# A change to a kernel

A Trainium2 kernel in Tile for eight cores. Each change is traced through the code before it is run; then its result is given, and at the end why.

## The reference

~~~python
import numpy as np
import jax
import jax.numpy as jnp
def _softmax(x, axis=-1):
    return jax.nn.softmax(x, axis=axis)
def _gelu(x):
    return jax.nn.gelu(x, approximate=True)
def _silu(x):
    return jax.nn.silu(x)
def _sigmoid(x):
    return jax.nn.sigmoid(x)
def _layernorm(x, axis=-1, eps=1e-05):
    m = jnp.mean(x, axis=axis, keepdims=True)
    v = jnp.var(x, axis=axis, keepdims=True)
    return (x - m) / jnp.sqrt(v + eps)
def _scatter_add(tgt, idx, src, axis=0):
    return tgt.at[idx].add(src)
def _segment_sum(src, seg, n):
    return jax.ops.segment_sum(src, seg, n)
kernel_name = 'mk_seq_preln_d1_jaxref_r8_f909ba'
def setup_float32(seed: int=0):
    np.random.seed(seed)
    _w = jnp.asarray
    def _L0_attn_setup():
        import jax, jax.numpy as jnp
        import numpy as np
        D_MODEL = 128
        N_HEADS = 16
        D_K = D_MODEL // N_HEADS
        B, S = (4, 256)
        key = jax.random.key(0)
        ks = jax.random.split(key, 9)
        sc = 1.0 / np.sqrt(D_MODEL)
        return {'x': jax.random.normal(ks[0], (B, S, D_MODEL), dtype=jnp.float32), 'Wq': jax.random.normal(ks[1], (D_MODEL, D_MODEL), dtype=jnp.float32) * sc, 'bq': jax.random.normal(ks[2], (D_MODEL,), dtype=jnp.float32) * 0.02, 'Wk': jax.random.normal(ks[3], (D_MODEL, D_MODEL), dtype=jnp.float32) * sc, 'bk': jax.random.normal(ks[4], (D_MODEL,), dtype=jnp.float32) * 0.02, 'Wv': jax.random.normal(ks[5], (D_MODEL, D_MODEL), dtype=jnp.float32) * sc, 'bv': jax.random.normal(ks[6], (D_MODEL,), dtype=jnp.float32) * 0.02, 'Wo': jax.random.normal(ks[7], (D_MODEL, D_MODEL), dtype=jnp.float32) * sc, 'bo': jax.random.normal(ks[8], (D_MODEL,), dtype=jnp.float32) * 0.02}
    _L0_attn_in = _L0_attn_setup()
    def _L0_ffn_setup():
        import jax, jax.numpy as jnp
        import numpy as np
        B, S, D, F, E = (8, 128, 128, 512, 8)
        EPS = 1e-05
        key = jax.random.key(0)
        ks = jax.random.split(key, 4)
        s = 0.02
        return {'input_features': jax.random.normal(ks[0], (B, S, D), jnp.float32), 'centroids': jax.random.normal(ks[1], (E, D), jnp.float32) * 0.1, 'ln_g': jnp.ones((E, D), jnp.float32), 'ln_b': jnp.zeros((E, D), jnp.float32), 'w1': jax.random.normal(ks[2], (E, D, F), jnp.float32) * s, 'b1': jnp.zeros((E, F), jnp.float32), 'w2': jax.random.normal(ks[3], (E, F, D), jnp.float32) * s, 'b2': jnp.zeros((E, D), jnp.float32)}
    _L0_ffn_in = _L0_ffn_setup()
    _d = {'L0_attn_x': _L0_attn_in['x'], 'L0_attn_Wq': _L0_attn_in['Wq'], 'L0_attn_bq': _L0_attn_in['bq'], 'L0_attn_Wk': _L0_attn_in['Wk'], 'L0_attn_bk': _L0_attn_in['bk'], 'L0_attn_Wv': _L0_attn_in['Wv'], 'L0_attn_bv': _L0_attn_in['bv'], 'L0_attn_Wo': _L0_attn_in['Wo'], 'L0_attn_bo': _L0_attn_in['bo'], 'L0_ffn_centroids': _L0_ffn_in['centroids'], 'L0_ffn_ln_g': _L0_ffn_in['ln_g'], 'L0_ffn_ln_b': _L0_ffn_in['ln_b'], 'L0_ffn_w1': _L0_ffn_in['w1'], 'L0_ffn_b1': _L0_ffn_in['b1'], 'L0_ffn_w2': _L0_ffn_in['w2'], 'L0_ffn_b2': _L0_ffn_in['b2']}
    _x0 = _d['L0_attn_x']
    _d['L0_attn_x'] = jax.random.normal(jax.random.fold_in(jax.random.key(0), 1), (4, 1024, 128), dtype=_x0.dtype)
    del _x0
    return _d
def reference_float32(L0_attn_x, L0_attn_Wq, L0_attn_bq, L0_attn_Wk, L0_attn_bk, L0_attn_Wv, L0_attn_bv, L0_attn_Wo, L0_attn_bo, L0_ffn_centroids, L0_ffn_ln_g, L0_ffn_ln_b, L0_ffn_w1, L0_ffn_b1, L0_ffn_w2, L0_ffn_b2):
    def _L0_attn_ref(x, Wq, bq, Wk, bk, Wv, bv, Wo, bo):
        import jax, jax.numpy as jnp
        import numpy as np
        D_MODEL = 128
        N_HEADS = 16
        D_K = D_MODEL // N_HEADS
        B, S = (4, 256)
        b, s, _ = x.shape
        q = (x @ Wq + bq).reshape(b, s, N_HEADS, D_K).transpose(0, 2, 1, 3)
        k = (x @ Wk + bk).reshape(b, s, N_HEADS, D_K).transpose(0, 2, 1, 3)
        v = (x @ Wv + bv).reshape(b, s, N_HEADS, D_K).transpose(0, 2, 1, 3)
        scores = jnp.einsum('bhqd,bhkd->bhqk', q, k) / jnp.sqrt(jnp.float32(D_K))
        attn = jax.nn.softmax(scores, axis=-1)
        out = jnp.einsum('bhqk,bhkd->bhqd', attn, v)
        out = out.transpose(0, 2, 1, 3).reshape(b, s, D_MODEL)
        return out @ Wo + bo
    def _L0_ffn_ref(input_features, centroids, ln_g, ln_b, w1, b1, w2, b2):
        import jax, jax.numpy as jnp
        import numpy as np
        B, S, D, F, E = (8, 128, 128, 512, 8)
        EPS = 1e-05
        x = input_features.reshape(-1, D)
        aff = jax.lax.stop_gradient(x @ centroids.T)
        eid = jnp.argmax(aff, axis=-1)
        alpha = jax.nn.sigmoid(jnp.sum(x * centroids[eid], axis=-1, keepdims=True))
        mu = jnp.mean(x, axis=-1, keepdims=True)
        var = jnp.mean((x - mu) ** 2, axis=-1, keepdims=True)
        xn = (x - mu) * jax.lax.rsqrt(var + EPS)
        xln = xn * ln_g[eid] + ln_b[eid]
        onehot = jax.nn.one_hot(eid, E, dtype=x.dtype)
        ffn = jnp.zeros_like(x)
        for e in range(E):
            h = jax.nn.relu(xln @ w1[e] + b1[e])
            ffn = ffn + onehot[:, e:e + 1] * (h @ w2[e] + b2[e])
        out = x + alpha * ffn
        return out.reshape(input_features.shape)
    x = L0_attn_x
    x = x + _L0_attn_ref(_layernorm(x, axis=-1), L0_attn_Wq, L0_attn_bq, L0_attn_Wk, L0_attn_bk, L0_attn_Wv, L0_attn_bv, L0_attn_Wo, L0_attn_bo)
    x = x + _L0_ffn_ref(_layernorm(x, axis=-1), L0_ffn_centroids, L0_ffn_ln_g, L0_ffn_ln_b, L0_ffn_w1, L0_ffn_b1, L0_ffn_w2, L0_ffn_b2)
    return x
_drawn_inputs = setup_float32
def setup_float32(seed=0):
    import zlib
    import numpy as np
    out = dict(_drawn_inputs(seed))
    spreads = {'L0_ffn_ln_g': (1.0, 0.6),
     'L0_ffn_ln_b': (0.0, 2.0),
     'L0_ffn_b1': (0.0, 0.638),
     'L0_ffn_b2': (0.0, 0.1)}
    factors = {'L0_attn_bq': 21.886, 'L0_attn_bk': 64.0}
    for name, (base, spread) in spreads.items():
        noise = np.random.default_rng([zlib.crc32(name.encode()), seed]).standard_normal(out[name].shape)
        drawn = base * np.exp(spread * noise) if base else spread * noise
        out[name] = jnp.asarray(drawn.astype(out[name].dtype))
    for name, factor in factors.items():
        out[name] = (out[name] * factor).astype(out[name].dtype)
    return out
def setup_inputs():
    return {k: jnp.asarray(v).astype(jnp.bfloat16) for k, v in setup_float32(0).items()}
def reference(**inputs):
    out = reference_float32(**{k: v.astype(jnp.float32) for k, v in inputs.items()})
    return jax.tree.map(lambda v: v.astype(jnp.bfloat16), out)
~~~

## The kernel

This version passes the check below. Lines that stand in the diff are not repeated here, as marked.

~~~python
import math
from concourse import mybir
import concourse.bass as bass
from concourse.masks import make_identity
F32 = mybir.dt.float32
BF = mybir.dt.bfloat16
AF = mybir.ActivationFunctionType
OP = mybir.AluOpType
# ... lines 9 to 14 stand in the diff
    nc = tc.nc
    out = outs[0]
# ... lines 17 to 159 stand in the diff
                        QT[32 * j:32 * j + 32, g, t * 128:(t + 1) * 128],
                        start=True, stop=True,
                    )
            ps = []
            for s in ss:
# ... lines 165 to 202 stand in the diff
                def s_w(e=e):
                    ps = msp.tile([128, 512], F32, tag="m", name="w1ps")
                    nc.tensor.matmul(ps[:], mln[:, e, :], w1[:, e, :], start=True, stop=False)
                    nc.tensor.matmul(ps[:], selc[:, e, :], b1r[:], start=False, stop=True)
                    nc.vector.tensor_copy(w1p[:, e, :], ps[:])
                yield s_w
        every = [cst.tile([128, 8, 128], BF, name=f"every{t}") for t in range(4)]
        mine = [cst.tile([128, 128], BF, name=f"mine{t}") for t in range(4)]
        class Post:
            def __init__(self, t, cc, tail=False):
                self.t, self.cc, self.tail = t, cc, tail
            def ps(self, shape, dt, name):
                if self.tail:
                    return scp.tile(shape, dt, tag="s", name=name)
                return msp.tile(shape, dt, tag="m", name=name)
            def outp(self):
                t = self.t
                ps = self.ps([128, 128], F32, "ops")
# ... lines 221 to 227 stand in the diff
                nc.vector.bn_aggr(m2[:], s6[:])
                ve = wk.tile([128, 2], F32, tag="ve", name="ve")
                nc.vector.tensor_scalar(ve[:, 0:1], m2[:, 1:2], EPS, None, op0=OP.add)
                nc.vector.tensor_scalar(ve[:, 1:2], m2[:, 1:2], 1.0 + EPS, EPS * EPS, op0=OP.mult, op1=OP.add)
                r2 = wk.tile([128, 2], F32, tag="r2", name="r2")
                if self.tail:
                    lv = wk.tile([128, 2], F32, tag="lv", name="lv")
                    nc.scalar.activation(lv[:], ve[:], AF.Ln)
                    nc.scalar.activation(r2[:], lv[:], AF.Exp, scale=-0.5)
                else:
                    nc.gpsimd.tensor_tensor(r2[:], ve[:], mhalf[:, 0:2], op=OP.pow)
# ... lines 239 to 245 stand in the diff
                nc.gpsimd.tensor_scalar(xs[:], x1[:], m2[:, 0:1], r2[:, 0:1], op0=OP.subtract, op1=OP.mult)
                nc.gpsimd.tensor_add(xs[:], xs[:], x1[:])
                self.xn, self.xs, self.rho, self.xb = xn, xs, rho, xb
            def tr(self):
                ps = self.ps([128, 128], F32, "xnps")
                nc.tensor.transpose(ps[:], self.xn[:], identf[:])
# ... lines 252 to 257 stand in the diff
                nc.tensor.matmul(ps[:], self.xnf[:], gT[:, 64:72], start=True, stop=True)
                af = wk.tile([128, 8], F32, tag="af", name="af")
                nc.vector.tensor_copy(af[:], ps[:])
                m8 = wk.tile([128, 8], F32, tag="m8", name="m8")
                i8 = wk.tile([128, 8], mybir.dt.uint32, tag="i8", name="i8")
                nc.vector.max_with_indices(out_max=m8[:], out_indices=i8[:], in_=af[:])
                i0 = wk.tile([128, 1], F32, tag="i0", name="i0")
                nc.vector.tensor_copy(i0[:], i8[:, 0:1])
# ... lines 266 to 274 stand in the diff
                ez = wk.tile([128, 1], F32, tag="ez", name="ez")
                nc.scalar.activation(ez[:], z[:], AF.Exp, scale=-1.0)
                nc.vector.tensor_scalar(ez[:], ez[:], 1.0, None, op0=OP.add)
                nc.vector.reciprocal(ez[:], ez[:])
# ... lines 279 to 284 stand in the diff
                nc.gpsimd.tensor_add(bt[:, 0:2, :], bt[:, 0:2, :], bt[:, 2:4, :])
                nc.gpsimd.tensor_add(bt[:, 0, :], bt[:, 0, :], bt[:, 1, :])
                nc.gpsimd.tensor_add(self.xs[:], self.xs[:], bt[:, 0, :])
            def xm(self, q):
                if q == 0:
                    self.xmt = wk.tile([128, NE, 128], BF, tag="xm", name="xm")
                    self.ht = wk.tile([128, 4, 128], BF, tag="ht", name="ht")
                ps = self.ps([128, 4, 128], F32, "xmps")
                nc.tensor.matmul(ps[:], self.xb[:], self.dm[:, 4 * q:4 * q + 4, :], start=True, stop=True)
                nc.vector.tensor_copy(self.xmt[:, 4 * q:4 * q + 4, :], ps[:])
            def h(self, f):
                ps = self.ps([128, 128], F32, "hps")
                for e in range(NE):
                    nc.tensor.matmul(ps[:], w1p[:, e, f * 128:(f + 1) * 128], self.xmt[:, e, :], start=(e == 0), stop=(e == NE - 1))
                nc.vector.tensor_scalar(self.ht[:, f, :], ps[:], 0.0, None, op0=OP.max)
            def y(self, q):
                ps = self.ps([128, 2, 128], F32, "yps")
                for f in range(4):
                    nc.tensor.matmul(ps[:], self.ht[:, f, :], w2[:, f, 2 * q:2 * q + 2, :], start=(f == 0), stop=(f == 3))
                self.comb(ps, 2 * q)
            def comb(self, ps, e0):
                for i in range(2):
                    e = e0 + i
# ... lines 308 to 319 stand in the diff
                    for f in range(4):
                        nc.tensor.matmul(ps[:, f, :], w1p[:, e, f * 128:(f + 1) * 128], xbt[:], start=True, stop=True)
                    ht = wk.tile([128, 4, 128], BF, tag=f"hd{e}", name="hd")
                    if e % 2 == 0:
                        nc.scalar.activation(ht[:], ps[:], AF.Relu)
                    else:
                        nc.vector.tensor_scalar(ht[:], ps[:], 0.0, None, op0=OP.max)
# ... lines 327 to 392 stand in the diff
~~~

## The check

Each version is built for the chip and then run in the instruction-level simulator with its race detector on. The run must end, and the outputs must be finite and agree with the reference within bounds. A version can fail by a data race, a semaphore race, a deadlock, NaN or inf, wrong values, a read of memory that it has not written, or a refusal by the build. The simulator fills memory that was never written with NaN and refuses most reads of bytes that still belong to an earlier tile. Tile gives a tile its slot at its first write; tiles of one tag take their slots in the order in which the code first writes them, while other ready work may be reordered; a deadlock over slots is found when the kernel is built.

## Change 1, to the kernel above

~~~diff
--- before.py
+++ after.py
@@ -9,6 +9,7 @@
 ET = mybir.EngineType
 EPS = 1e-5
 NE = 8
+ONES2 = 1.001945495605469
 def input_shard_spec():
     return {"L0_attn_x": (("core_a", "core_b"), None, None)}
 def kernel(tc, ins, outs):
@@ -17,143 +18,184 @@
     x_in = ins["L0_attn_x"]
     with (
         tc.sbuf_pool(name="cst", bufs=1) as cst,
-        tc.sbuf_pool(name="pp", bufs=8) as pp,
+        tc.sbuf_pool(name="pp", bufs=14) as pp,
         tc.sbuf_pool(name="wk", bufs=2) as wk,
         tc.psum_pool(name="sc", bufs=3) as scp,
-        tc.psum_pool(name="pv", bufs=1) as pvp,
-        tc.psum_pool(name="ms", bufs=1) as msp,
+        tc.psum_pool(name="ms", bufs=2) as msp,
     ):
-        pid = nc.sync.partition_id()
-        half = pid % 2
-        xt = cst.tile([128, 8, 128], BF, name="xt")
-        wraw = {n: cst.tile([128, 128], BF, name="raw" + n) for n in ("Wq", "Wk", "Wv")}
-        brow = cst.tile([1, 2, 16, 32], BF, name="brow")
-        nc.vector.memset(brow[:], 0.0)
-        nc.vector.memset(brow[:, 1, :, 8:9], 1.0)
-        for n in ("Wk", "Wq"):
-            nc.scalar.dma_start(out=wraw[n][:], in_=ins["L0_attn_" + n][:, :])
-        nc.scalar.dma_start(out=brow[:, 1, :, 0:8], in_=ins["L0_attn_bk"][:].rearrange("(o h d) -> o h d", o=1, d=8))
-        nc.scalar.dma_start(out=brow[:, 0, :, 0:8], in_=ins["L0_attn_bq"][:].rearrange("(o h d) -> o h d", o=1, d=8))
-        nc.scalar.dma_start(out=wraw["Wv"][:], in_=ins["L0_attn_Wv"][:, :])
-        bvb = cst.tile([128, 16, 8], BF, name="bvb")
-        nc.scalar.dma_start(out=bvb[:].rearrange("p h d -> p (h d)"), in_=ins["L0_attn_bv"][:].partition_broadcast(128))
-        nc.sync.dma_start(out=xt[:, 0:4, :], in_=x_in[0, bass.ds(half * 512, 512), :].rearrange("(p t) d -> p t d", t=4))
-        nc.sync.dma_start(out=xt[:, 4:8, :], in_=x_in[0, bass.ds(512 - half * 512, 512), :].rearrange("(p t) d -> p t d", t=4))
-        nc.scalar.preload_act_table_set("natural_log_exp_and_others")
-        wqp = cst.tile([128, 16, 32], BF, name="wqp")
-        wkp = cst.tile([128, 16, 32], BF, name="wkp")
-        nc.vector.memset(wkp[:].bitcast(F32), 0.0)
-        nc.vector.memset(wqp[:].bitcast(F32), 0.0)
-        epst = cst.tile([128, 1], F32, name="epst")
-        nc.vector.memset(epst[:], EPS)
-        mhalf = cst.tile([128, 4], F32, name="mhalf")
-        nc.gpsimd.memset(mhalf[:], -0.5)
-        one1 = cst.tile([1, 1], BF, name="one1")
-        nc.vector.memset(one1[:], 1.0)
-        ident = cst.tile([128, 128], BF, name="ident")
-        make_identity(nc, ident[:])
-        vaug = cst.tile([128, 8, 16, 32], BF, name="vaug")
-        nc.gpsimd.memset(vaug[:], 1.0)
-        wop = cst.tile([128, 4, 128], BF, name="wop")
-        nc.gpsimd.memset(wop[:], 0.0)
-        gbc = cst.tile([128, 128], BF, name="gbc")
-        nc.gpsimd.memset(gbc[:], 0.0)
-        nc.sync.dma_start(out=gbc[0:8, :], in_=ins["L0_ffn_ln_g"][:, :])
-        nc.sync.dma_start(out=gbc[32:40, :], in_=ins["L0_ffn_ln_b"][:, :])
-        nc.sync.dma_start(out=gbc[64:72, :], in_=ins["L0_ffn_centroids"][:, :])
-        b1r = cst.tile([8, 512], BF, name="b1r")
-        nc.sync.dma_start(out=b1r[:], in_=ins["L0_ffn_b1"][:, :])
-        w1 = cst.tile([128, NE, 512], BF, name="w1")
-        w2 = cst.tile([128, 4, NE, 128], BF, name="w2")
-        for e in range(0, NE, 2):
-            nc.sync.dma_start(out=w1[:, e:e + 2, :], in_=ins["L0_ffn_w1"][e:e + 2, :, :].rearrange("e d f -> d e f"))
-        for j in range(4):
-            nc.sync.dma_start(
-                out=wop[32 * j:32 * j + 8, :, :],
-                in_=ins["L0_attn_Wo"][:, :].rearrange("(g j d) m -> j d g m", g=4, j=4)[j],
-            )
-        nc.sync.dma_start(out=wop[8:9, 0, :], in_=ins["L0_attn_bo"][:].rearrange("(o m) -> o m", o=1))
-        b2bc = cst.tile([128, NE, 128], BF, name="b2bc")
-        nc.sync.dma_start(out=b2bc[:].rearrange("p e m -> p (e m)"), in_=ins["L0_ffn_b2"][:, :].rearrange("e m -> (e m)").partition_broadcast(128))
-        for f in range(4):
-            nc.sync.dma_start(out=w2[:, f], in_=ins["L0_ffn_w2"][:, f * 128:(f + 1) * 128, :].rearrange("e f m -> f e m"))
-        iota8 = cst.tile([128, 8], F32, name="iota8")
-        nc.gpsimd.iota(iota8[:], pattern=[[1, 8]], base=0, channel_multiplier=0, allow_small_or_imprecise_dtypes=True)
-        identf = cst.tile([128, 128], F32, name="identf")
-        nc.gpsimd.tensor_copy(identf[:], ident[:])
-        ident3 = cst.tile([128, 128], BF, name="ident3")
-        lastr = cst.tile([128, 1], F32, name="lastr")
-        nc.gpsimd.tensor_copy(lastr[:], ident[:, 127:128])
-        nc.gpsimd.tensor_scalar(ident3[:], ident[:], lastr[:], None, op0=OP.subtract)
-        nc.gpsimd.memset(ident3[:, 127:128], 0.0)
-        selc = cst.tile([8, 8, 128], BF, name="selc")
-        nc.gpsimd.memset(selc[:], 0.0)
-        nc.gpsimd.tensor_copy(selc[:, :, 127:128].rearrange("k e o -> k (e o)"), ident[0:8, 0:8])
-        mln = cst.tile([128, NE, 128], BF, name="mln")
-        w1p = cst.tile([128, NE, 512], BF, name="w1p")
-        gT = cst.tile([128, 72], F32, name="gT")
-        xT = cst.tile([128, 1024], BF, name="xT")
-        QT = cst.tile([128, 4, 512], BF, name="QT")
-        KT = cst.tile([128, 4, 1024], BF, name="KT")
-        bcol = cst.tile([128, 8], F32, name="bcol")
-        xnb = [cst.tile([128, 128], BF, name=f"xnb{i}") for i in range(2)]
-        for i in range(2):
-            nc.gpsimd.memset(xnb[i][:, 127:128], 1.0)
-        st = cst.tile([128, 8, 6], F32, name="st")
-        mv = cst.tile([128, 8, 2], F32, name="mv")
-        rstd = cst.tile([128, 8], F32, name="rstd")
-        xh = cst.tile([128, 8, 128], BF, name="xh")
-        def prep_w(dst, n):
-            nc.vector.tensor_copy(dst[:, :, 0:8], wraw[n][:].rearrange("p (h d) -> p h d", d=8))
-        def ln_half(hf):
-            sl = slice(hf * 4, hf * 4 + 4)
-            for t in range(hf * 4, hf * 4 + 4):
-                nc.vector.bn_stats(st[:, t, :], xt[:, t, :])
-                nc.vector.bn_aggr(mv[:, t, :], st[:, t, :])
-            if hf == 0:
-                nc.scalar.activation(rstd[:, sl], mv[:, sl, 1], AF.Ln, bias=epst[:])
-                nc.scalar.activation(rstd[:, sl], rstd[:, sl], AF.Exp, scale=-0.5)
-            else:
-                nc.gpsimd.tensor_scalar(rstd[:, sl], mv[:, sl, 1], EPS, None, op0=OP.add)
-                nc.gpsimd.tensor_tensor(rstd[:, sl], rstd[:, sl], mhalf[:], op=OP.pow)
-            for t in range(hf * 4, hf * 4 + 4):
-                nc.vector.tensor_scalar(xh[:, t, :], xt[:, t, :], mv[:, t, 0:1], rstd[:, t:t + 1], op0=OP.subtract, op1=OP.mult)
-            if hf == 0:
-                tp = scp.tile([128, 512], BF, tag="s", name="tp")
-            else:
-                tp = msp.tile([128, 512], BF, tag="m", name="tp")
+        C = lambda shape, dt, name: cst.tile(shape, dt, name=name)
+        xt = C([128, 2, 2, 2, 128], BF, "xt")
+        xtf = xt[:].rearrange("p a h i d -> p (a h i) d")
+        xq = C([128, 2, 2, 128], BF, "xq")
+        wraw = {n: C([128, 128], BF, "raw" + n) for n in ("Wq", "Wk", "Wv")}
+        brow = C([1, 2, 16, 32], BF, "brow")
+        bvb = C([128, 16, 8], BF, "bvb")
+        wqp = C([128, 16, 32], BF, "wqp")
+        wkp = C([128, 16, 32], BF, "wkp")
+        epst = C([128, 1], F32, "epst")
+        mhalf = C([128, 4], F32, "mhalf")
+        one1 = C([1, 128], BF, "one1")
+        ident = C([128, 128], BF, "ident")
+        vaug = C([128, 8, 16, 32], BF, "vaug")
+        wop = C([128, 4, 128], BF, "wop")
+        gbc = C([128, 128], BF, "gbc")
+        b1r = C([8, 512], BF, "b1r")
+        w1 = C([128, NE, 512], BF, "w1")
+        w2 = C([128, 4, NE, 128], BF, "w2")
+        b2bc = C([128, NE, 128], BF, "b2bc")
+        iota8 = C([128, 8], F32, "iota8")
+        identf = C([128, 128], F32, "identf")
+        ident3 = C([128, 128], BF, "ident3")
+        lastr = C([128, 1], F32, "lastr")
+        selc = C([8, 8, 128], BF, "selc")
+        mln = C([128, NE, 128], BF, "mln")
+        w1p = C([128, NE, 512], BF, "w1p")
+        gT = C([128, 72], F32, "gT")
+        gTb = C([128, 8], BF, "gTb")
+        xT = C([128, 1024], BF, "xT")
+        QT = C([128, 4, 512], BF, "QT")
+        KT = C([128, 4, 1024], BF, "KT")
+        bcol = C([128, 8], F32, "bcol")
+        xnb = [C([128, 128], BF, f"xnb{i}") for i in range(2)]
+        xbt = C([128, 128], BF, "xbt")
+        st = C([128, 8, 6], F32, "st")
+        mv = C([128, 8, 2], F32, "mv")
+        rstd = C([128, 8], F32, "rstd")
+        nmr = C([128, 8], F32, "nmr")
+        xh = C([128, 8, 128], BF, "xh")
+        with tc.manual_schedule():
+            half_pe = nc.tensor.partition_id() % 2
+            half_pool = nc.gpsimd.partition_id() % 2
+            xv = x_in[0].rearrange("(h p a i) d -> a p h (i d)", h=2, a=2, i=2)
+            for a in range(2):
+                nc.sync.dma_start(out=xt[:, a].rearrange("p h i d -> p h (i d)"), in_=xv[a])
+            for n in ("Wk", "Wq"):
+                nc.scalar.dma_start(out=wraw[n][:], in_=ins["L0_attn_" + n][:, :])
+            nc.scalar.preload_act_table_set("natural_log_exp_and_others")
+            nc.gpsimd.memset(brow[:], 0.0)
+            nc.gpsimd.memset(brow[:, 1, :, 8:9], 1.0)
+            nc.sync.dma_start(out=brow[:, 1, :, 0:8], in_=ins["L0_attn_bk"][:].rearrange("(o h d) -> o h d", o=1, d=8))
+            nc.sync.dma_start(out=brow[:, 0, :, 0:8], in_=ins["L0_attn_bq"][:].rearrange("(o h d) -> o h d", o=1, d=8))
+            nc.sync.dma_start(out=wraw["Wv"][:], in_=ins["L0_attn_Wv"][:, :])
+            nc.sync.dma_start(out=bvb[:].rearrange("p h d -> p (h d)"), in_=ins["L0_attn_bv"][:].partition_broadcast(128))
+            make_identity(nc, ident[:])
+            nc.gpsimd.memset(one1[:], 1.0)
+            nc.gpsimd.memset(gbc[:], 0.0)
+            nc.sync.dma_start(out=gbc[0:8, :], in_=ins["L0_ffn_ln_g"][:, :])
+            nc.sync.dma_start(out=gbc[32:40, :], in_=ins["L0_ffn_ln_b"][:, :])
+            nc.sync.dma_start(out=gbc[64:72, :], in_=ins["L0_ffn_centroids"][:, :])
+            nc.sync.dma_start(out=b1r[:], in_=ins["L0_ffn_b1"][:, :])
+            for e in range(0, NE, 2):
+                nc.sync.dma_start(out=w1[:, e:e + 2, :], in_=ins["L0_ffn_w1"][e:e + 2, :, :].rearrange("e d f -> d e f"))
+            nc.gpsimd.memset(wop[:], 0.0)
+            for j in range(4):
+                nc.sync.dma_start(
+                    out=wop[32 * j:32 * j + 8, :, :],
+                    in_=ins["L0_attn_Wo"][:, :].rearrange("(g j d) m -> j d g m", g=4, j=4)[j],
+                )
+            nc.sync.dma_start(out=wop[8:9, 0, :], in_=ins["L0_attn_bo"][:].rearrange("(o m) -> o m", o=1))
+            nc.sync.dma_start(out=b2bc[:].rearrange("p e m -> p (e m)"), in_=ins["L0_ffn_b2"][:, :].rearrange("e m -> (e m)").partition_broadcast(128))
+            for f in range(4):
+                nc.sync.dma_start(out=w2[:, f], in_=ins["L0_ffn_w2"][:, f * 128:(f + 1) * 128, :].rearrange("e f m -> f e m"))
+            nc.gpsimd.memset(vaug[:].bitcast(F32), ONES2)
+            nc.gpsimd.memset(mhalf[:], -0.5)
+            nc.gpsimd.tensor_copy(lastr[:], ident[:, 127:128])
+            nc.gpsimd.tensor_scalar(ident3[:], ident[:], lastr[:], None, op0=OP.subtract)
+            nc.gpsimd.memset(ident3[:, 127:128], 0.0)
+            nc.gpsimd.memset(selc[:].bitcast(F32), 0.0)
+            nc.gpsimd.tensor_copy(selc[:, :, 127:128].rearrange("k e o -> k (e o)"), ident[0:8, 0:8])
+            nc.gpsimd.tensor_copy(identf[:], ident[:])
+            nc.gpsimd.iota(iota8[:], pattern=[[1, 8]], base=0, channel_multiplier=0, allow_small_or_imprecise_dtypes=True)
+            for i in range(2):
+                nc.gpsimd.memset(xnb[i][:, 127:128], 1.0)
+            nc.gpsimd.tensor_copy(xq[:], xt[:, :, bass.ds(half_pool, 1), :, :].rearrange("p a h i d -> p a (h i) d"))
+            nc.vector.memset(epst[:], EPS)
+            nc.vector.memset(wkp[:].bitcast(F32), 0.0)
+            nc.vector.memset(wqp[:].bitcast(F32), 0.0)
+            nc.vector.memset(xbt[:], 1.0)
+            def prep_w(dst, n):
+                nc.vector.tensor_copy(dst[:, :, 0:8], wraw[n][:].rearrange("p (h d) -> p h d", d=8))
+            def stats(i):
+                nc.vector.bn_stats(st[:, i, :], xtf[:, i, :])
+            def aggr(i):
+                nc.vector.bn_aggr(mv[:, i, :], st[:, i, :])
+            def norm(i):
+                nc.vector.tensor_scalar(xh[:, i, :], xtf[:, i, :], mv[:, i, 0:1], rstd[:, i:i + 1], op0=OP.subtract, op1=OP.mult)
+            bp = msp.tile([128, 8], F32, tag="m", name="bp")
+            for i in range(8):
+                nc.tensor.matmul(bp[:, i:i + 1], brow[:].rearrange("o a h d -> o (a h d)")[:, i * 128:(i + 1) * 128], one1[:, 0:1], start=(i == 0), stop=True, skip_group_check=True)
+            prep_w(wkp, "Wk")
+            stats(0)
+            stats(1)
+            aggr(0)
+            stats(2)
+            aggr(1)
+            stats(3)
+            aggr(2)
+            aggr(3)
+            nc.scalar.activation(rstd[:, 0:4], mv[:, 0:4, 1], AF.Ln, bias=epst[:])
+            nc.scalar.activation(rstd[:, 0:4], rstd[:, 0:4], AF.Exp, scale=-0.5)
+            prep_w(wqp, "Wq")
+            nc.vector.tensor_copy(bcol[:], bp[:])
+            nc.vector.scalar_tensor_tensor(nmr[:, 2:4], mv[:, 2:4, 0], -1.0, rstd[:, 2:4], op0=OP.mult, op1=OP.mult)
+            norm(0)
+            norm(1)
+            for i in (2, 3):
+                nc.scalar.activation(xh[:, i, :], xtf[:, i, :], AF.Identity, scale=rstd[:, i:i + 1], bias=nmr[:, i:i + 1])
+            tp = scp.tile([128, 512], BF, tag="s", name="tp")
             for i in range(4):
-                nc.tensor.transpose(tp[:, i * 128:(i + 1) * 128], xh[:, hf * 4 + i, :], ident[:])
-            nc.vector.tensor_copy(xT[:, hf * 512:(hf + 1) * 512], tp[:])
-        wqf = wqp[:].rearrange("p h d -> p (h d)")
-        wkf = wkp[:].rearrange("p h d -> p (h d)")
-        def evac_bias(dst, src, b, eng):
-            if eng == "act":
-                nc.scalar.activation(dst, src, AF.Identity, bias=b)
-            else:
+                nc.tensor.transpose(tp[:, i * 128:(i + 1) * 128], xh[:, i, :], ident[:])
+            nc.vector.tensor_copy(xT[:, 0:256], tp[:, 0:256])
+            nc.scalar.copy(xT[:, 256:512], tp[:, 256:512])
+            wqf = wqp[:].rearrange("p h d -> p (h d)")
+            wkf = wkp[:].rearrange("p h d -> p (h d)")
+            xTv = xT[:].rearrange("p (a h n) -> p a h n", a=2, h=2)
+            def bias_add(dst, src, b):
                 nc.vector.tensor_scalar(dst, src, b, None, op0=OP.add)
-        def proj_q(g, pool, tag, eng):
-            ps = pool.tile([128, 512], F32, tag=tag, name="qps")
-            nc.tensor.matmul(ps[:], wqf[:, g * 128:(g + 1) * 128], xT[:, 0:512], start=True, stop=True)
-            evac_bias(QT[:, g, :], ps[:], bcol[:, g:g + 1], eng)
-        def proj_k(g, hf, pool, tag, eng):
-            ps = pool.tile([128, 512], F32, tag=tag, name="kps")
-            nc.tensor.matmul(ps[:], wkf[:, g * 128:(g + 1) * 128], xT[:, hf * 512:(hf + 1) * 512], start=True, stop=True)
-            evac_bias(KT[:, g, hf * 512:(hf + 1) * 512], ps[:], bcol[:, 4 + g:5 + g], eng)
-        def proj_v(hf, pool, tag):
-            ps = pool.tile([128, 4, 16, 8], F32, tag=tag, name="vps")
+            kps = scp.tile([128, 512], F32, tag="s", name="kps")
+            nc.tensor.matmul(kps[:], wkf[:, 0:128], xT[:, 0:512], start=True, stop=True)
+            qps = scp.tile([128, 256], F32, tag="s", name="qps")
+            nc.tensor.matmul(qps[:], wqf[:, 0:128], xTv[:, 0, bass.ds(half_pe, 1), :], start=True, stop=True)
+            bias_add(KT[:, 0, 0:256], kps[:, 0:256], bcol[:, 4:5])
+            nc.scalar.activation(KT[:, 0, 256:512], kps[:, 256:512], AF.Identity, bias=bcol[:, 4:5])
+            bias_add(QT[:, 0, 0:256], qps[:], bcol[:, 0:1])
+        def proj_q(g, a):
+            ps = msp.tile([128, 256], F32, tag="m", name="qps")
+            nc.tensor.matmul(ps[:], wqf[:, g * 128:(g + 1) * 128], xTv[:, a, bass.ds(half_pe, 1), :], start=True, stop=True)
+            bias_add(QT[:, g, a * 256:(a + 1) * 256], ps[:], bcol[:, g:g + 1])
+        def proj_k(g, a):
+            ps = msp.tile([128, 512], F32, tag="m", name="kps")
+            nc.tensor.matmul(ps[:], wkf[:, g * 128:(g + 1) * 128], xT[:, a * 512:(a + 1) * 512], start=True, stop=True)
+            bias_add(KT[:, g, a * 512:(a + 1) * 512], ps[:], bcol[:, 4 + g:5 + g])
+        def ln_b():
+            for i in range(4, 8):
+                stats(i)
+                aggr(i)
+            nc.gpsimd.tensor_scalar(rstd[:, 4:8], mv[:, 4:8, 1], EPS, None, op0=OP.add)
+            nc.gpsimd.tensor_tensor(rstd[:, 4:8], rstd[:, 4:8], mhalf[:], op=OP.pow)
+        def ln_c():
+            for i in range(4, 8):
+                norm(i)
+            tp = msp.tile([128, 512], BF, tag="m", name="tp")
             for i in range(4):
-                nc.tensor.matmul(ps[:, i].rearrange("p h d -> p (h d)"), xT[:, (hf * 4 + i) * 128:(hf * 4 + i + 1) * 128], wraw["Wv"][:], start=True, stop=True)
+                nc.tensor.transpose(tp[:, i * 128:(i + 1) * 128], xh[:, 4 + i, :], ident[:])
+            nc.vector.tensor_copy(xT[:, 512:1024], tp[:])
+        def proj_v(a):
+            ps = msp.tile([128, 4, 16, 8], F32, tag="m", name="vps")
+            for i in range(4):
+                nc.tensor.matmul(ps[:, i].rearrange("p h d -> p (h d)"), xT[:, (a * 4 + i) * 128:(a * 4 + i + 1) * 128], wraw["Wv"][:], start=True, stop=True)
             nc.vector.tensor_tensor(
-                vaug[:, hf * 4:hf * 4 + 4, :, 0:8], ps[:],
+                vaug[:, a * 4:a * 4 + 4, :, 0:8], ps[:],
                 bvb[:].unsqueeze(1).to_broadcast([128, 4, 16, 8]), op=OP.add)
         sc_scale = 1.0 / math.sqrt(8.0)
-        def scores(r):
-            t, g, hf = r // 8, (r // 2) % 4, r % 2
+        order = [(0, g, a) for a in range(2) for g in range(4)]
+        order += [(t, g, a) for t in range(1, 4) for g in range(4) for a in range(2)]
+        P = {}
+        def scores(t, g, a):
             ss = [scp.tile([128, 2, 512], F32, tag="s", name="s") for _ in range(2)]
             for u in range(4):
                 for j in range(4):
-                    kt = hf * 4 + u
+                    kt = a * 4 + u
                     nc.tensor.matmul(
                         ss[j // 2][:, j % 2, u * 128:(u + 1) * 128],
                         KT[32 * j:32 * j + 32, g, kt * 128:(kt + 1) * 128],
@@ -165,38 +207,35 @@
                 p = pp.tile([128, 2, 512], BF, tag="p", name="p")
                 nc.scalar.activation(p[:], s[:], AF.Exp, scale=sc_scale)
                 ps.append(p)
-            return ps
-        cur = {}
+            P[(t, g, a)] = ps
         obs = {}
-        def pv(r, ps):
-            t, g, hf = r // 8, (r // 2) % 4, r % 2
-            if hf == 0:
-                cur["o"] = pvp.tile([128, 128], F32, tag="o", name="o")
-            o = cur["o"]
-            for u in range(4):
-                for j in range(4):
-                    nc.tensor.matmul(
-                        o[32 * j:32 * j + 32, :], vaug[:, hf * 4 + u, 4 * g + j, :],
-                        ps[j // 2][:, j % 2, u * 128:(u + 1) * 128],
-                        start=(hf == 0 and u == 0), stop=(hf == 1 and u == 3),
-                    )
-            if hf == 1:
-                ot = wk.tile([128, 4, 32], F32, tag="ot", name="ot")
-                nc.vector.transpose(ot[:].rearrange("p a d -> p (a d)"), o[:])
-                rc = wk.tile([128, 4], F32, tag="rc", name="rc")
-                nc.vector.reciprocal(rc[:], ot[:, :, 8])
-                on = wk.tile([128, 4, 32], BF, tag="on", name="on")
-                nc.vector.tensor_tensor(on[:], ot[:], rc[:].unsqueeze(2).to_broadcast([128, 4, 32]), op=OP.mult)
-                ob = wk.tile([128, 128], BF, tag=f"ob{g}", name="ob")
-                nc.vector.transpose(ob[:], on[:].rearrange("p a d -> p (a d)"))
-                obs[(t, g)] = ob
+        def pv(t, g):
+            o = msp.tile([128, 128], F32, tag="m", name="o")
+            for a in range(2):
+                ps = P.pop((t, g, a))
+                for u in range(4):
+                    for j in range(4):
+                        nc.tensor.matmul(
+                            o[32 * j:32 * j + 32, :], vaug[:, a * 4 + u, 4 * g + j, :],
+                            ps[j // 2][:, j % 2, u * 128:(u + 1) * 128],
+                            start=(a == 0 and u == 0), stop=(a == 1 and u == 3),
+                        )
+            ot = wk.tile([128, 4, 32], F32, tag="ot", name="ot")
+            nc.vector.transpose(ot[:].rearrange("p a d -> p (a d)"), o[:])
+            rc = wk.tile([128, 4], F32, tag="rc", name="rc")
+            nc.vector.reciprocal(rc[:], ot[:, :, 8])
+            on = wk.tile([128, 4, 32], BF, tag="on", name="on")
+            nc.vector.tensor_tensor(on[:], ot[:], rc[:].unsqueeze(2).to_broadcast([128, 4, 32]), op=OP.mult)
+            ob = wk.tile([128, 128], BF, tag=f"ob{g}", name="ob")
+            nc.vector.transpose(ob[:], on[:].rearrange("p a d -> p (a d)"))
+            obs[(t, g)] = ob
         def setup_slices():
             def s_gbc():
                 ps = msp.tile([128, 128], BF, tag="m", name="gps")
                 nc.tensor.transpose(ps[:], gbc[:], ident[:])
                 nc.vector.tensor_copy(gT[:], ps[:, 0:72])
-                for e in range(NE):
-                    nc.gpsimd.tensor_scalar(mln[:, e, :], ident3[:], gT[:, e:e + 1], None, op0=OP.mult)
+                nc.vector.tensor_copy(gTb[:], ps[:, 0:8])
+                nc.gpsimd.tensor_tensor(mln[:], ident3[:].unsqueeze(1).to_broadcast([128, NE, 128]), gTb[:].unsqueeze(2).to_broadcast([128, NE, 128]), op=OP.mult)
                 nc.gpsimd.tensor_copy(mln[:, :, 127:128].rearrange("p e o -> p (e o)"), gT[:, 32:40])
             yield s_gbc
             for e in range(NE):
@@ -221,7 +260,7 @@
                 for g in range(4):
                     nc.tensor.matmul(ps[:], obs[(t, g)][:], wop[:, g, :], start=(g == 0), stop=(g == 3))
                 x1 = wk.tile([128, 128], F32, tag="x1", name="x1")
-                nc.vector.tensor_tensor(x1[:], ps[:], xt[:, t, :], op=OP.add)
+                nc.vector.tensor_tensor(x1[:], ps[:], xq[:, t // 2, t % 2, :], op=OP.add)
                 s6 = wk.tile([128, 6], F32, tag="s6", name="s6")
                 nc.vector.bn_stats(s6[:], x1[:])
                 m2 = wk.tile([128, 2], F32, tag="m2", name="m2")
@@ -239,7 +278,8 @@
                 xn = wk.tile([128, 128], F32, tag="xn", name="xn")
                 nc.vector.tensor_scalar(xn[:], x1[:], m2[:, 0:1], r2[:, 1:2], op0=OP.subtract, op1=OP.mult)
                 xb = xnb[t % 2]
-                nc.gpsimd.tensor_copy(xb[:, 0:127], xn[:, 0:127])
+                if not self.tail:
+                    nc.gpsimd.tensor_copy(xb[:, 0:127], xn[:, 0:127])
                 rho = wk.tile([128, 1], F32, tag="rho", name="rho")
                 nc.vector.scalar_tensor_tensor(rho[:], ve[:, 1:2], r2[:, 0:1], r2[:, 1:2], op0=OP.mult, op1=OP.mult)
                 xs = wk.tile([128, 128], F32, tag="xs", name="xs")
@@ -252,6 +292,8 @@
                 xnf = wk.tile([128, 128], F32, tag="xnf", name="xnf")
                 nc.vector.tensor_copy(xnf[:], ps[:])
                 self.xnf = xnf
+                if self.tail:
+                    nc.scalar.copy(xbt[0:127, :], ps[0:127, :])
             def route(self):
                 t = self.t
                 ps = self.ps([128, 8], F32, "afps")
@@ -266,9 +308,10 @@
                 oh = wk.tile([128, 8], F32, tag="oh", name="oh")
                 nc.vector.tensor_scalar(oh[:], iota8[:], i0[:], None, op0=OP.is_equal)
                 if not self.tail:
+                    ohb = wk.tile([128, 8], BF, tag="ohb", name="ohb")
+                    nc.vector.tensor_copy(ohb[:], oh[:])
                     dm = wk.tile([128, NE, 128], BF, tag="dm", name="dm")
-                    for e in range(NE):
-                        nc.gpsimd.tensor_scalar(dm[:, e, :], ident[:], oh[:, e:e + 1], None, op0=OP.mult)
+                    nc.vector.tensor_tensor(dm[:], ident[:].unsqueeze(1).to_broadcast([128, NE, 128]), ohb[:].unsqueeze(2).to_broadcast([128, NE, 128]), op=OP.mult)
                     self.dm = dm
                 z = wk.tile([128, 1], F32, tag="z", name="z")
                 nc.vector.tensor_scalar(z[:], m8[:, 0:1], self.rho[:], -80.0, op0=OP.mult, op1=OP.max)
@@ -279,6 +322,8 @@
                 am = wk.tile([128, 8], F32, tag="am", name="am")
                 nc.vector.tensor_scalar(am[:], oh[:], ez[:], None, op0=OP.mult)
                 self.am = am
+                if self.tail:
+                    return
                 bt = wk.tile([128, NE, 128], F32, tag="bt", name="bt")
                 nc.gpsimd.tensor_tensor(bt[:], b2bc[:], am[:].unsqueeze(2).to_broadcast([128, NE, 128]), op=OP.mult)
                 nc.gpsimd.tensor_add(bt[:, 0:4, :], bt[:, 0:4, :], bt[:, 4:8, :])
@@ -308,12 +353,12 @@
                     dst = mine[self.t] if e == NE - 1 else self.xs
                     nc.vector.scalar_tensor_tensor(dst[:], ps[:, i, :], self.am[:, e:e + 1], self.xs[:], op0=OP.mult, op1=OP.add)
                 if e0 == NE - 2:
-                    self.cc.remote_dma_broadcast_einops(every[self.t][:], mine[self.t][:], remote_sem=self.cc.sems[self.t], repeat="R p f -> S p R f")
+                    cc, t = self.cc, self.t
+                    cc.remote_dma_broadcast_einops(every[t][:], mine[t][:], remote_sem=cc.sems[t], repeat="R p f -> S p R f")
+                    cc.wait_inc(cc.sems[t], 16, acquire=[every[t][:]])
+                    nc.sync.dma_start(out=oview[:, 0:4, t, :], in_=every[t][:, 0:4, :])
+                    (nc.scalar if self.tail else nc.sync).dma_start(out=oview[:, 4:8, t, :], in_=every[t][:, 4:8, :])
             def dense(self):
-                ps = self.ps([128, 128], BF, "xtps")
-                nc.tensor.transpose(ps[:], self.xb[:], ident[:])
-                xbt = wk.tile([128, 128], BF, tag="xbt", name="xbt")
-                nc.scalar.copy(xbt[:], ps[:])
                 hts = []
                 for e in range(NE):
                     ps = self.ps([128, 4, 128], F32, "hps")
@@ -327,66 +372,57 @@
                     hts.append(ht)
                 for q in range(4):
                     ps = self.ps([128, 2, 128], F32, "yps")
+                    nc.tensor.matmul(ps[:], one1[:], b2bc[0:1, 2 * q:2 * q + 2, :], start=True, stop=False, skip_group_check=True)
                     for i in range(2):
                         e = 2 * q + i
                         for f in range(4):
-                            nc.tensor.matmul(ps[:, i, :], hts[e][:, f, :], w2[:, f, e, :], start=(f == 0), stop=(f == 3))
+                            nc.tensor.matmul(ps[:, i, :], hts[e][:, f, :], w2[:, f, e, :], start=False, stop=(f == 3), skip_group_check=True)
                     self.comb(ps, 2 * q)
         oview = out[:, :, :].rearrange("b (h p t) d -> p (b h) t d", h=2, t=4)
-        def emit_out(t, cc):
-            cc.wait_inc(cc.sems[t], 16, acquire=[every[t][:]])
-            nc.sync.dma_start(out=oview[:, 0:4, t, :], in_=every[t][:, 0:4, :])
-            nc.sync.dma_start(out=oview[:, 4:8, t, :], in_=every[t][:, 4:8, :])
-        prep_w(wkp, "Wk")
-        prep_w(wqp, "Wq")
-        bp = msp.tile([128, 8], F32, tag="m", name="bp")
-        for i in range(8):
-            nc.tensor.matmul(bp[:, i:i + 1], brow[:].rearrange("o a h d -> o (a h d)")[:, i * 128:(i + 1) * 128], one1[:], start=(i == 0), stop=True, skip_group_check=True)
-        nc.vector.tensor_copy(bcol[:], bp[:])
-        ln_half(0)
-        proj_k(0, 0, scp, "s", "dve")
-        proj_q(0, scp, "s", "act")
         with tc.collective(replica_groups=[list(range(8))], shared_outs=[e[:] for e in every], sems=4) as cc:
-            with tc.manual_schedule(engines={ET.PE}):
-                todo = {r: [] for r in range(0, 40)}
-                def at(r, *fns):
-                    todo[r].extend(fns)
-                at(0, lambda: ln_half(1), lambda: proj_k(0, 1, msp, "m", "dve"), lambda: proj_v(0, msp, "m"))
-                at(1, lambda: proj_k(1, 0, msp, "m", "dve"), lambda: proj_q(1, msp, "m", "dve"))
-                at(2, lambda: proj_v(1, msp, "m"), lambda: proj_k(1, 1, msp, "m", "dve"))
-                at(3, lambda: proj_k(2, 0, msp, "m", "dve"), lambda: proj_q(2, msp, "m", "dve"))
-                at(4, lambda: proj_k(2, 1, msp, "m", "dve"), lambda: proj_k(3, 0, msp, "m", "dve"))
-                at(5, lambda: proj_q(3, msp, "m", "dve"), lambda: proj_k(3, 1, msp, "m", "dve"))
+            with tc.manual_schedule(engines={ET.PE, ET.Activation}):
+                todo = {k: [] for k in range(0, 40)}
+                def at(k, *fns):
+                    todo[k].extend(fns)
+                L = lambda f, *a: (lambda: f(*a))
+                at(0, L(proj_k, 1, 0), L(proj_q, 1, 0), ln_b)
+                at(1, L(proj_k, 2, 0), L(proj_q, 2, 0), ln_c)
+                at(2, L(proj_k, 3, 0), L(proj_q, 3, 0), L(proj_k, 0, 1))
+                at(3, L(proj_v, 0), L(proj_k, 1, 1))
+                at(4, L(proj_k, 2, 1), L(proj_v, 1))
+                at(5, L(proj_k, 3, 1), L(proj_q, 0, 1))
+                at(6, L(proj_q, 1, 1))
+                at(7, L(proj_q, 2, 1))
+                at(8, L(proj_q, 3, 1))
                 sl = list(setup_slices())
                 at(6, sl[0])
-                for e in range(NE):
-                    at(7 + e, sl[1 + e])
+                for e, k in enumerate([9, 10, 10, 11, 12, 12, 13, 14]):
+                    at(k, sl[1 + e])
+                for g in range(4):
+                    todo[6 + g].insert(0, L(pv, 0, g))
+                    for t in range(1, 4):
+                        todo[8 * t + 2 * g + 3].insert(0, L(pv, t, g))
                 posts = [Post(t, cc) for t in range(3)] + [Post(3, cc, True)]
-                base = [10, 18, 26]
-                for t in range(3):
-                    P, b = posts[t], base[t]
-                    if t < 2:
-                        plan = [(0, P.outp), (1, P.tr), (2, P.route), (4, lambda P=P: P.xm(0)), (5, lambda P=P: P.xm(1))]
-                        plan += [(6 + f, lambda P=P, f=f: P.h(f)) for f in range(4)]
-                        plan += [(10 + q, lambda P=P, q=q: P.y(q)) for q in range(4)]
-                    else:
-                        plan = [(0, P.outp), (1, P.tr), (1, P.route), (3, lambda P=P: P.xm(0)), (3, lambda P=P: P.xm(1))]
-                        plan += [(4 + f // 2, lambda P=P, f=f: P.h(f)) for f in range(4)]
-                        plan += [(6 + q // 2, lambda P=P, q=q: P.y(q)) for q in range(4)]
-                    for k, fn in plan:
-                        at(b + k, fn)
-                pst = {}
-                for r in range(0, 34):
-                    if r < 32:
-                        pst[r] = scores(r)
-                    if r >= 2:
-                        pv(r - 2, pst.pop(r - 2))
-                    for fn in todo[r]:
+                def place(p, b, plan):
+                    for k, names in plan.items():
+                        for nm in names.split():
+                            f = getattr(p, nm.rstrip("0123456789"))
+                            at(b + k, L(f, int(nm[-1])) if nm[-1].isdigit() else f)
+                place(posts[0], 10, {0: "outp", 2: "tr", 3: "route", 5: "xm0", 6: "xm1", 7: "h0", 8: "h1 h2", 9: "h3", 10: "y0 y1", 11: "y2", 12: "y3"})
+                place(posts[1], 18, {0: "outp", 2: "tr", 3: "route", 5: "xm0", 6: "xm1 h0", 7: "h1", 8: "h2 h3", 9: "y0", 10: "y1 y2", 11: "y3"})
+                place(posts[2], 26, {0: "outp", 2: "tr", 3: "route", 5: "xm0", 6: "xm1 h0 h1"})
+                for k in range(0, 33):
+                    if k < 32:
+                        scores(*order[k])
+                    for fn in todo[k]:
                         fn()
-                P = posts[3]
-                P.outp()
-                P.tr()
-                P.route()
-                P.dense()
-            for t in range(4):
-                emit_out(t, cc)
+                p2, p3 = posts[2], posts[3]
+                pv(3, 3)
+                p2.h(2)
+                p2.h(3)
+                p3.outp()
+                for q in range(4):
+                    p2.y(q)
+                p3.tr()
+                p3.route()
+                p3.dense()
~~~

### Trace

1. Hunks in diff order.
 - New constant `ONES2 = 1.001945495605469`.
 - Pools: `pp` goes from 8 to 14 bufs, `pv` is dropped, and `ms` goes from 1 to 2 banks.
 - Prologue rewritten under `manual_schedule`: `xt` is token-major by (a, h, i), `xq` holds this core's rows, `one1` is [1,128], `vaug` is filled by a bitcast memset, and there are new `nmr`, `gTb`, `xbt`.
 - `proj_*`, `ln_c` use tag "m"; scores are keyed (t, g, a); `pv` takes both halves at once in tag "m".
 - `s_gbc` makes `mln` with one broadcast multiply; `outp` reads `xq`; the tail uses `xbt`.
 - `route` makes `dm` on VectorE and skips `bt` in the tail.
 - `comb` now waits and stores; `dense` adds b2 through a K=1 matmul.
 - The plan of `todo` is new, and Activation is also under manual order.

2. PSUM: an "s" tile [128,2,512] F32 is 4 KiB, two banks; three make 6. "m" is one bank at most (`kps` 512 F32 = 2 KiB); two make 8. All 8 banks are used, none over.

3. Token layout. `xv` is "(h p a i) d", so token = 512h + 4p + 2a + i. Flat tile a*4+h*2+i goes to the same 128-column block of `xT`. `xTv[:, a, ds(half,1), :]` gives 256 columns, i = 0 and 1, stored at `QT` a*256, so query tile t = 2a+i. `oview` uses "(h p t)" with t=4, and `xq[:, t // 2, t % 2, :]` is the same token. Keys and V both use block a*4+u, so key order is consistent.

4. Head order. Does an in-order queue block another? Sync loads `xt` first, and those loads need nothing. The Pool queue needs `xt` only at `xq`, and of Pool's work the later sync loads into `gbc` and `wop` wait only for memsets ahead of that copy. PE does `bp` (needs `brow`, `one1`), then the transposes of `xh`, then `kps` and `qps`. VectorE's order is stats, `bcol`, norms, evacuation. No cycle appears. `tp` and `kps` are each read by VectorE and ScalarE in one bank, a collision on the chip by the Trainium skill's PSUM page; the framework orders same-bank pairs of engines within a tensor, which closes it.

5. Slots of `pp`. Each scores call makes 2 tiles; 14 slots hold 7 units. Units 0..6 fill them at k=0..6. `pv(0,0)` is put first in `todo[6]`, after `scores(6)`, and frees units 0 and 4. Unit 7 is issued at k=7, after it on PE. At k=7 `pv(0,1)` frees 1 and 5 before unit 8; at k=8 and 9 the other two follow. Later, `pv(1,0)` is at 11 with units 8 and 9 made. No slot wait points backwards.

6. Producers before readers. order[1] needs g=1, a=0: `proj_k(1,0)` and `proj_q(1,0)` at k=0. order[4]=(0,0,1) needs `proj_k(0,1)`, at k=2 after `ln_c` at 1. order[7] needs `proj_k(3,1)`, at 5. V comes at 3 and 4, ahead of `pv` at 6. t=2 starts at k=16, and `proj_q(3,1)` is at 8. `pv(0,3)` at 9 precedes `outp` at 10; `pv(1,3)` at 17 precedes 18; `pv(2,3)` at 25 precedes 26. `todo[33]` is never run, and `pv(3,3)` is called explicitly, so `P.pop` happens once. `s_w(7)` at 14 precedes `h0` at 17.

7. Tail b2. `one1[:]` (K=1, M=128) times `b2bc[0:1, ...]` with `start=True` writes 256 columns and clears the bank's bits first; the eight w2 matmuls use `start=False` and add. `comb` multiplies by `am`, so alpha*(h w2 + b2) stands, and the skipped `bt` is not missed. `xbt` is memset to 1.0, then rows 0 to 126 are copied, so row 127 stays 1.0 as the bias row of `w1p`.

8. Exit waits. The removed `emit_out` held four `wait_inc`. They now stand in `comb`, guarded by `e0 == NE - 2`, once per t, each after its own broadcast with its own `cc.sems[t]` and an acquire of `every[t]`. Both stores read the acquired tile, the scalar-queue one included. Increment count per semaphore is unchanged.

9. The memset `nc.gpsimd.memset(vaug[:].bitcast(F32), ONES2)`. Does the fp32 word hold two bf16 ones? bf16 1.0 is 0x3F80, so the pair needs 0x3F803F80, with mantissa 0x3F80 = 16256, or 1 + 16256/8388608 = 1.001937866. The constant is 1.001945495605469: 0.001945495605469 * 8388608 = 16320 = 0x3FC0. The word is 0x3F803FC0. The high half is 1.0; the low half, 0x3FC0, is bf16 1.5.

10. Which elements take 1.5? In a word the low half is the even element. `proj_v` overwrites only 0..7 of each 32. Element 8 is even, so it is 1.5, and so is every even element to 30. `rc` is `reciprocal(rc[:], ot[:, :, 8])`, so the softmax denominator is 1.5 times the sum of exponentials. Elements 0..7 of `on` come out as 2/3 of the attention output, in every head, query and core. Element 8 itself becomes 1 after the division, so the `bo` row of `wop` is still right. The rest meet zero rows of `wop`.

11. Is the loss visible? Everything is finite. The attention addition lacks a third before the residual: scores of order one over 1024 keys average V down, so the attention term may be only several hundredths against x of order one, an error of about 0.02. But x1 then goes through two norms, and the router takes an argmax; shifted affinities change the expert of some tokens, whose FFN term then differs as a whole. The reference also enlarges bq and bk, which act only through this attention. The bound itself is left out.

12. Weighing: the order, slots, banks and waits traced close. The fault certain on every schedule is the 1.5 in the denominator column. The forecast is finite outputs with wrong values; the only doubt is how loose the bound is.

Verdict before the run: it gives wrong values (chance of passing: 10 in 100).

### Result

The version gave wrong values.

~~~text
AssertionError: relative error 4.721593e-02 > 2e-2
assert 0.047215927622821174 < 0.02
~~~

## Trying a fix

Steps 9 and 10 found it: `ONES2` is 0x3F803FC0, so column 8, the denominator, holds 1.5. The message's 0.0472 against 2e-2 fits that loss. The repair must supply 0x3F803F80, exactly 1 + 127/65536; correcting the constant keeps the bitcast memset.

~~~diff
--- before.py
+++ after.py
@@ -10,5 +10,5 @@
 EPS = 1e-5
 NE = 8
-ONES2 = 1.001945495605469
+ONES2 = 1.0019378662109375
 def input_shard_spec():
     return {"L0_attn_x": (("core_a", "core_b"), None, None)}
~~~

1 + 16256/8388608 is exact in fp32, and both halves of its word are bf16 1.0. Column 8 then sums the exponentials plainly, and the attention output regains its third. No count, slot, order or byte of space changes. The other bitcast memsets write 0.0 and are sound. What remains is a second numeric fault hidden under 0.0472, perhaps in the tail's b2 matmul or `xbt`; both trace correctly, so a pass is likely. Chance of passing: 93 in 100.

The patched version passed the check.

The pass confirms that the constant was the whole failure this check saw, and that no second numeric fault large enough to exceed the bound stood behind it; the patched version was not run on a chip. The patch cures the fault and gives up nothing of the change, since the fill through `bitcast(F32)` stays. Writing 1.0 as bf16 at the `vaug` memset would also mend it, but would take back that part.

## Why change 1 failed

The deciding rule is how two bf16 elements share one fp32 word: the Trainium skill's VectorE page puts the earlier element in the low 16 bits, so a fill by bitcast gives every element 1.0 only if both halves of the word are 0x3F80; a wrong half does harm where an element that keeps it is read and matters. Before the change, `nc.gpsimd.memset(vaug[:], 1.0)` wrote bf16 directly, so no constant had to be packed. A chip would hold the same bytes and give wrong outputs too; not run.

The trace in hindsight. Steps 9 and 10 decided it, and their arithmetic holds on recount. The bo row stays at 1, as step 10 says, because element 8 is divided by itself.

Step 11 rested on a guess about the size of the attention term and on a bound that was not printed. The message settles that doubt: the error is more than twice the bound. How the error splits among residual, router and FFN was not run.

Step 4 closed the two-engine reads of `tp` and `kps` by Tile's same-bank ordering. The patched version differs from the failing one only in the constant and passed, so no order, slot or semaphore fault was reported in the rest; that settles nothing about the chip.

To carry over. When a bf16 fill is replaced by a memset through an fp32 bitcast, convert the constant to its 32-bit word and check both halves. Then find which elements keep the fill and who reads them, here the even element 8 as the softmax denominator.
